# A change to a kernel

A Trainium2 kernel in raw Bass. Each change is traced through the code before it is run; then its result is given, and at the end why.

## The inputs

From the reference program:

~~~python
kernel_name = 'mk_dlrm_tower_d1_rec_r8_3e640b'
~~~

The reference program's inputs, by name, type and shape:

~~~text
dense_ctx: float32 [2048, 16]
ids: int32 [2048, 32]
tbl_0: float32 [1250, 64]
tbl_1: float32 [1250, 64]
tbl_2: float32 [1000, 64]
tbl_3: float32 [12500, 64]
tbl_4: float32 [125000, 64]
tbl_5: float32 [1250, 64]
tbl_6: float32 [1000, 64]
tbl_7: float32 [1250, 64]
tbl_8: float32 [1250, 64]
tbl_9: float32 [125000, 64]
tbl_10: float32 [1000, 64]
tbl_11: float32 [12500, 64]
tbl_12: float32 [1000, 64]
tbl_13: float32 [1000, 64]
tbl_14: float32 [125000, 64]
tbl_15: float32 [1000, 64]
tbl_16: float32 [1000, 64]
tbl_17: float32 [12500, 64]
tbl_18: float32 [1250, 64]
tbl_19: float32 [1000, 64]
tbl_20: float32 [12500, 64]
tbl_21: float32 [1000, 64]
tbl_22: float32 [1250, 64]
tbl_23: float32 [1000, 64]
tbl_24: float32 [1000, 64]
tbl_25: float32 [1000, 64]
tbl_26: float32 [1250, 64]
tbl_27: float32 [1250, 64]
tbl_28: float32 [12500, 64]
tbl_29: float32 [12500, 64]
tbl_30: float32 [1000, 64]
tbl_31: float32 [1000, 64]
W_top1: float32 [512, 512]
b_top1: float32 [512]
W_top2: float32 [512, 256]
b_top2: float32 [256]
W_top3: float32 [256, 1]
L0_rec_kernel: float32 [64, 496, 64]
~~~

## The kernel

This version passes the check below.

~~~python
from contextlib import ExitStack
import numpy as np
import concourse.bass as bass
from concourse import mybir
F32 = mybir.dt.float32
F32R = mybir.dt.float32r
I32 = mybir.dt.int32
U32 = mybir.dt.uint32
ALU = mybir.AluOpType
ACT = mybir.ActivationFunctionType
BATCH, FIELDS, DIM, DENSE = 2048, 32, 64, 16
H1, H2 = 512, 256
PAIRS = FIELDS * (FIELDS - 1) // 2
PHASES = FIELDS // 2
N = 256
SUBS = N // 128
TILES = BATCH // N
K_COLS = PAIRS * DIM
PIECE = 1024
PIECES = K_COLS // PIECE
K_LOADS = (PIECES + 1) // 2
Z_BLOCKS = (PAIRS + DENSE) // 128
H1_BLOCKS, H2_BLOCKS = H1 // 128, H2 // 128
MLP_STEPS = H1_BLOCKS + H2_BLOCKS + 1
MLP_AT = {n + 1: n for n in range(MLP_STEPS)}
STAGE_SLOTS = 8
MOVING_SLOTS = 4
T_SLOTS = 2
PROD_SLOTS = 4
SUM_LAG = 3
K_SLOTS = 3
def plan():
    k_order, at = [], {}
    for m in range(PHASES):
        at[(2 * m, 2 * m + 1)] = len(k_order) * DIM
        k_order.append((2 * m, 2 * m + 1))
        for k in ([m - 1] if m % 2 else []) + list(range(m - m % 2)):
            for c in (2 * m, 2 * m + 1):
                for r in (2 * k, 2 * k + 1):
                    at[(r, c)] = len(k_order) * DIM
                    k_order.append((r, c))
    items = []
    for m in range(PHASES):
        if m % 2:
            chunks = [(at[(2 * m - 2, c)], 2 * DIM, c) for c in (2 * m, 2 * m + 1)]
            chunks += [(at[(2 * n, 2 * n + 1)], DIM, 2 * n + 1) for n in (m - 1, m)]
            items.append({"m": m, "k": m - 1, "tail": m // 2, "chunks": chunks})
        for k in range(0, m - 1, 2):
            chunks = [(at[(2 * kk, c)], 2 * DIM, c) for kk in (k, k + 1) for c in (2 * m, 2 * m + 1)]
            items.append({"m": m, "k": k, "tail": None, "chunks": chunks})
    def pair_row(r, c):
        return r * (FIELDS - 1) - r * (r - 1) // 2 + c - r - 1
    z_rows = [None] * (PAIRS + DENSE)
    per_block = len(items) // Z_BLOCKS
    for i, item in enumerate(items):
        for q, (_, columns, c) in enumerate(item["chunks"]):
            row = 128 * (i // per_block) + 32 * q + 2 * (i % per_block)
            if columns == DIM:
                z_rows[row] = pair_row(c - 1, c)
                z_rows[row + 1] = PAIRS + 2 * item["tail"] + q - 2
            else:
                k = item["k"] + (q // 2 if item["tail"] is None else 0)
                z_rows[row] = pair_row(2 * k, c)
                z_rows[row + 1] = pair_row(2 * k + 1, c)
    assert sorted(z_rows) == list(range(PAIRS + DENSE))
    return [pair_row(r, c) for r, c in k_order], items, z_rows
HALVES = (slice(0, 64), slice(64, 128))
K_ORDER, ITEM_LIST, Z_ROWS = plan()
ITEMS = len(ITEM_LIST)
ITEMS_PER_BLOCK = ITEMS // Z_BLOCKS
FIRST_ITEM = [next(i for i, x in enumerate(ITEM_LIST) if x["m"] >= m) for m in range(PHASES)]
LAST_ITEM = [max(i for i, x in enumerate(ITEM_LIST) if m in {c // 2 for _, _, c in x["chunks"]})
             for m in range(PHASES)]
LAST_USE = [max(i for i, x in enumerate(ITEM_LIST) if k in (x["k"], x["k"] + 1))
            for k in range(PHASES)]
TAIL_ITEM = [i for i, x in enumerate(ITEM_LIST) if x["tail"] is not None]
EARLY = 4
PREPARE = {i: [] for i in range(ITEMS + 1)}
for _p in range(EARLY, PHASES):
    PREPARE[max(LAST_ITEM[_p - MOVING_SLOTS] + 1, FIRST_ITEM[_p] - 6, _p - 3)].append((0, _p))
for _p in range(EARLY - 1):
    PREPARE[FIRST_ITEM[PHASES - 1] + 2 + _p].append((1, _p))
PREPARE[ITEMS].append((1, EARLY - 1))
def last_piece(i):
    return max(col + width - 1 for col, width, _ in ITEM_LIST[i]["chunks"]) // PIECE
K_FIRST = 8
K_LEAD = 20
K_AT = {i: [] for i in range(ITEMS)}
for _piece in range(K_FIRST, PIECES):
    _first = next(i for i in range(ITEMS) if last_piece(i) >= _piece)
    K_AT[max(0, _first - K_LEAD)].append(_piece)
def wait_count(engine, semaphore, count):
    if isinstance(count, int) and count <= 0:
        return
    engine.wait_ge(semaphore, count)
def dlrm_tower(nc, ids, tables, kernel, w1, b1, w2, b2, w3, dense, sel_in, ident_in, y_out):
    ctx = ExitStack()
    with ctx:
        def sb(name, shape, dt=F32):
            return ctx.enter_context(nc.sbuf_tensor(name, shape, dt))
        def sem(name):
            return ctx.enter_context(nc.semaphore(name))
        k_halves = sb("k_halves", [128, K_COLS], F32R)
        stage = sb("stage", [128, STAGE_SLOTS, SUBS, 2 * DIM])
        e_t = sb("e_t", [128, PHASES, N])
        moving = sb("moving", [128, MOVING_SLOTS, 2, 2, N], F32R)
        prod = sb("prod", [128, PROD_SLOTS, 4, N])
        k_raw = sb("k_raw", [128, K_SLOTS, PIECE])
        w1_sb = k_raw[:, 0:2, :].rearrange("p a (b n) -> p (a b) n", n=H1)
        w2_sb = k_raw[:, 2, :].rearrange("p (b n) -> p b n", n=H2)
        z_sb = sb("z_sb", [128, Z_BLOCKS, N])
        h1_sb = sb("h1_sb", [128, H1_BLOCKS, N])
        y_sb = h1_sb[0:1, 0, :]
        h2_sb = sb("h2_sb", [128, H2_BLOCKS, N])
        w3_sb = sb("w3_sb", [128, H2_BLOCKS])
        b1_sb = sb("b1_sb", [128, H1_BLOCKS])
        b2_sb = sb("b2_sb", [128, H2_BLOCKS])
        sel = sb("sel", [128, 62])
        ident = sb("ident", [128, 128])
        idx = sb("idx", [128, 2, 32], I32)
        t_ps = ctx.enter_context(nc.psum_tensor("t_ps", [128, T_SLOTS, 4, N], F32))
        z_ps = ctx.enter_context(nc.psum_tensor("z_ps", [128, 2, 512], F32))
        e_ps = ctx.enter_context(nc.psum_tensor("e_ps", [128, 512], F32))
        mlp_ps = ctx.enter_context(nc.psum_tensor("mlp_ps", [128, 512], F32))
        ident_loaded = sem("ident_loaded")
        sel_loaded = sem("sel_loaded")
        mlp_weights_loaded = sem("mlp_weights_loaded")
        k_loaded = [sem(f"k_loaded{s}") for s in range(K_SLOTS)]
        k_rounded = sem("k_rounded")
        k_prepared = sem("k_prepared")
        idx_loaded = [sem(f"idx_loaded{h}") for h in range(2)]
        gathered = [sem(f"gathered{s}") for s in range(STAGE_SLOTS)]
        transposed = sem("transposed")
        upper_ready = sem("upper_ready")
        lower_ready = sem("lower_ready")
        moving_ready = sem("moving_ready")
        dense_loaded = [sem(f"dense_loaded{s}") for s in range(2)]
        half_formed = sem("half_formed")
        half_multiplied = sem("half_multiplied")
        item_summed = sem("item_summed")
        z_stored = sem("z_stored")
        mlp_formed = sem("mlp_formed")
        mlp_stored = sem("mlp_stored")
        y_written = sem("y_written")
        slots_granted = sem("slots_granted")
        def all_tiles(engine, tile):
            tile(0, True, False)
            with engine.Fori(1, TILES - 1) as t:
                tile(t, False, False)
            tile(TILES - 1, False, True)
        block = ctx.enter_context(nc.Block())
        @block.gpsimd
        def _(pool):
            half_pairs = PHASES // 2
            def load_idx(t, half):
                for s in range(STAGE_SLOTS):
                    wait_count(pool, gathered[s], (t * 2 + half - 1) * 64)
                pool.dma_start(idx[:, half, :], ids[t, half]).then_inc(idx_loaded[half], 16)
            def tile(t, first, last):
                for p in range(PHASES):
                    half = p // half_pairs
                    if p % half_pairs == 0:
                        pool.wait_ge(idx_loaded[half], (t + 1) * 16)
                    wait_count(pool, transposed, t * PHASES + p - STAGE_SLOTS + 1)
                    pool.sem_inc(slots_granted, 1)
                    for field in range(2):
                        for sub in range(SUBS):
                            column = (p % half_pairs) * 4 + 2 * field + sub
                            pool.indirect_dma_start(
                                stage[:, p % STAGE_SLOTS, sub, field * DIM:(field + 1) * DIM], None,
                                tables[2 * p + field],
                                bass.IndirectOffsetOnAxis(
                                    ap=idx[:, half, column:column + 1].bitcast(U32), axis=0),
                            ).then_inc(gathered[p % STAGE_SLOTS], 16)
                    if p == half_pairs - 1:
                        load_idx(t, 1)
                    if p == PHASES - 1 and not last:
                        load_idx(t + 1, 0)
            load_idx(0, 0)
            all_tiles(pool, tile)
        @block.sync
        def _(sp):
            def load_k(load):
                if load >= K_SLOTS:
                    sp.wait_ge(k_prepared, 2 * (load - K_SLOTS + 1))
                partitions = 128 if 2 * load + 1 < PIECES else 64
                sp.dma_start(k_raw[0:partitions, load % K_SLOTS, :], kernel[load, 0:partitions]
                             ).then_inc(k_loaded[load % K_SLOTS], 16)
            def after_piece(piece):
                if piece % 2 and piece // 2 + K_SLOTS < K_LOADS:
                    load_k(piece // 2 + K_SLOTS)
                if piece == PIECES - 1:
                    sp.wait_ge(k_prepared, PIECES)
                    for to, source in ((w1_sb, w1), (w2_sb, w2), (w3_sb[:], w3), (b1_sb[:], b1),
                                       (b2_sb[:], b2)):
                        sp.dma_start(to, source).then_inc(mlp_weights_loaded, 16)
            def load_dense(t, tail):
                i = TAIL_ITEM[tail]
                wait_count(sp, item_summed, t * ITEMS + i - PROD_SLOTS + 1)
                sp.dma_start(prod[DIM:DIM + 1, i % PROD_SLOTS, 2:4, :], dense[t, tail]
                             ).then_inc(dense_loaded[tail % 2], 16)
            def tile(t, first, last):
                for i in range(ITEMS):
                    if first:
                        for piece in K_AT[i]:
                            after_piece(piece)
                    if i + 1 in TAIL_ITEM:
                        load_dense(t, TAIL_ITEM.index(i + 1))
                if not last:
                    load_dense(t + 1, 0)
            sp.dma_start(ident[:], ident_in).then_inc(ident_loaded, 16)
            load_k(0)
            load_k(1)
            sp.dma_start(sel[:], sel_in).then_inc(sel_loaded, 16)
            load_k(2)
            load_dense(0, 0)
            for piece in range(K_FIRST):
                after_piece(piece)
            all_tiles(sp, tile)
        @block.tensor
        def _(pe):
            def transpose_pair(t, p):
                g = t * PHASES + p
                uses = 2 * t + p // STAGE_SLOTS + 1
                pe.wait_ge(gathered[p % STAGE_SLOTS], uses * 64)
                wait_count(pe, upper_ready, g)
                for sub in range(SUBS):
                    last = nc.tensor.transpose(e_ps[:, sub * 128:(sub + 1) * 128],
                                               stage[:, p % STAGE_SLOTS, sub, :], ident[:])
                last.then_inc(transposed, 1)
            def form(t, i, first):
                item = ITEM_LIST[i]
                if first:
                    pe.wait_ge(k_prepared, last_piece(i) + 1)
                pe.wait_ge(moving_ready, t * PHASES + item["m"] + 1)
                for q, (col, width, c) in enumerate(item["chunks"]):
                    if q % 2 == 0:
                        wait_count(pe, half_multiplied, 2 * (t * ITEMS + i - T_SLOTS) + q // 2 + 1)
                    for half in range(2):
                        last = nc.tensor.matmul(
                            t_ps[0:width, i % T_SLOTS, q, :], k_halves[:, col:col + width],
                            moving[:, (c // 2) % MOVING_SLOTS, c % 2, half, :],
                            start=(half == 0), stop=(half == 1))
                    if q % 2:
                        last.then_inc(half_formed, 1)
            def sum_item(t, i):
                item = ITEM_LIST[i]
                blk, s = divmod(i, ITEMS_PER_BLOCK)
                pe.wait_ge(half_multiplied, 2 * (t * ITEMS + i + 1))
                if item["tail"] is not None:
                    tail = item["tail"]
                    pe.wait_ge(dense_loaded[tail % 2], (t * (len(TAIL_ITEM) // 2) + tail // 2 + 1) * 16)
                if s == 0:
                    wait_count(pe, z_stored, t * Z_BLOCKS + blk - 1)
                for q, (_, width, _) in enumerate(item["chunks"]):
                    rows = 128 if width == 2 * DIM else DIM + 1
                    last = nc.tensor.matmul(
                        z_ps[32 * q:32 * q + 32, blk % 2, 0:N], sel[0:rows, 30 - 2 * s:62 - 2 * s],
                        prod[0:rows, i % PROD_SLOTS, q, :],
                        start=(s == 0), stop=(s == ITEMS_PER_BLOCK - 1))
                last.then_inc(item_summed, 1)
            def sum_two(t, i, first):
                if i >= 0:
                    sum_item(t, i)
                    sum_item(t, i + 1)
                elif not first:
                    sum_item(t - 1, ITEMS + i)
                    sum_item(t - 1, ITEMS + i + 1)
            def mlp_step(t, n):
                if n == 0:
                    pe.wait_ge(mlp_weights_loaded, 5 * 16)
                    pe.wait_ge(z_stored, (t + 1) * Z_BLOCKS)
                else:
                    pe.wait_ge(mlp_stored, t * MLP_STEPS + n)
                if n < H1_BLOCKS:
                    out, source, blocks = mlp_ps[:, 0:N], z_sb, Z_BLOCKS
                    weights = w1_sb[:, :, n * 128:(n + 1) * 128]
                elif n < MLP_STEPS - 1:
                    j = n - H1_BLOCKS
                    out, source, blocks = mlp_ps[:, 0:N], h1_sb, H1_BLOCKS
                    weights = w2_sb[:, :, j * 128:(j + 1) * 128]
                else:
                    out, source, blocks = mlp_ps[0:1, 0:N], h2_sb, H2_BLOCKS
                    weights = w3_sb[:].unsqueeze(2)
                for b in range(blocks):
                    last = nc.tensor.matmul(out, weights[:, b, :], source[:, b, :], start=(b == 0),
                                            stop=(b == blocks - 1))
                last.then_inc(mlp_formed, 1)
            def tile(t, first, last):
                for i in range(ITEMS + 1):
                    for ahead, p in PREPARE[i]:
                        if not (last and ahead):
                            transpose_pair(t + ahead, p)
                    if i < ITEMS:
                        form(t, i, first)
                        if i == 0:
                            sum_two(t, -2, first)
                        elif i % 2 and i > 1:
                            sum_two(t, i - SUM_LAG, first)
                        if i in MLP_AT and not first:
                            mlp_step(t - 1, MLP_AT[i])
            pe.wait_ge(ident_loaded, 16)
            for p in range(EARLY):
                transpose_pair(0, p)
            pe.wait_ge(sel_loaded, 16)
            all_tiles(pe, tile)
            sum_two(TILES, -2, False)
            for n in range(MLP_STEPS):
                mlp_step(TILES - 1, n)
        @block.vector
        def _(dve):
            def k_lower(piece):
                dve.wait_ge(k_rounded, piece + 1)
                here, there = HALVES[piece % 2], HALVES[1 - piece % 2]
                cols = slice(piece * PIECE, (piece + 1) * PIECE)
                nc.vector.tensor_tensor(k_halves[there, cols], k_raw[here, piece // 2 % K_SLOTS, :],
                                        k_halves[here, cols], ALU.subtract).then_inc(k_prepared, 1)
            def e_lower(t, p):
                dve.wait_ge(upper_ready, t * PHASES + p + 1)
                for field, here in enumerate(HALVES):
                    done = nc.vector.tensor_tensor(
                        moving[here, p % MOVING_SLOTS, field, 1, :], e_t[here, p, :],
                        moving[here, p % MOVING_SLOTS, field, 0, :], ALU.subtract)
                done.then_inc(lower_ready, 1)
            def multiply(t, i):
                item = ITEM_LIST[i]
                k, slot, target = item["k"], i % T_SLOTS, prod[:, i % PROD_SLOTS]
                wait_count(dve, item_summed, t * ITEMS + i - PROD_SLOTS + 1)
                for h in range(2):
                    dve.wait_ge(half_formed, 2 * (t * ITEMS + i) + h + 1)
                    if h == 0 or item["tail"] is None:
                        nc.vector.tensor_tensor(
                            target[:, 2 * h:2 * h + 2, :], t_ps[:, slot, 2 * h:2 * h + 2, :],
                            e_t[:, k + h:k + h + 1, :].to_broadcast([128, 2, N]), ALU.mult
                        ).then_inc(half_multiplied, 1)
                    else:
                        nc.vector.tensor_tensor(
                            target[0:DIM, 2:4, :], t_ps[0:DIM, slot, 2:4, :], e_t[0:DIM, k:k + 2, :],
                            ALU.mult).then_inc(half_multiplied, 1)
            def tile(t, first, last):
                for i in range(ITEMS + 1):
                    if i < ITEMS:
                        if first:
                            for piece in K_AT[i]:
                                k_lower(piece)
                        multiply(t, i)
                    for ahead, p in PREPARE[i]:
                        if not (last and ahead):
                            e_lower(t + ahead, p)
            for p in range(EARLY):
                for piece in range(p * K_FIRST // EARLY, (p + 1) * K_FIRST // EARLY):
                    k_lower(piece)
                e_lower(0, p)
            all_tiles(dve, tile)
        @block.scalar
        def _(act):
            def k_upper(piece):
                load = piece // 2
                act.wait_ge(k_loaded[load % K_SLOTS], (load // K_SLOTS + 1) * 16)
                here = HALVES[piece % 2]
                nc.scalar.copy(k_halves[here, piece * PIECE:(piece + 1) * PIECE],
                               k_raw[here, load % K_SLOTS, :]).then_inc(k_rounded, 1)
            def e_upper(t, p):
                act.wait_ge(transposed, t * PHASES + p + 1)
                if not isinstance(t, int) or t > 0:
                    act.wait_ge(half_multiplied, 2 * ((t - 1) * ITEMS + LAST_USE[p] + 1))
                nc.scalar.copy(e_t[:, p, :], e_ps[:, 0:N])
                before = t if p >= MOVING_SLOTS else t - 1
                wait_count(act, half_formed, 2 * (before * ITEMS + LAST_ITEM[p - MOVING_SLOTS] + 1))
                for field, here in enumerate(HALVES):
                    done = nc.scalar.copy(moving[here, p % MOVING_SLOTS, field, 0, :],
                                          e_ps[here, 0:N])
                done.then_inc(upper_ready, 1)
            def e_across(t, p):
                act.wait_ge(lower_ready, t * PHASES + p + 1)
                for field, here in enumerate(HALVES):
                    done = nc.scalar.copy(moving[HALVES[1 - field], p % MOVING_SLOTS, field],
                                          moving[here, p % MOVING_SLOTS, field])
                done.then_inc(moving_ready, 1)
            def store_z(t, blk):
                act.wait_ge(item_summed, t * ITEMS + (blk + 1) * ITEMS_PER_BLOCK)
                nc.scalar.copy(z_sb[:, blk, :], z_ps[:, blk % 2, 0:N]).then_inc(z_stored, 1)
            def mlp_step(t, n):
                act.wait_ge(mlp_formed, t * MLP_STEPS + n + 1)
                if n < H1_BLOCKS:
                    nc.scalar.activation(h1_sb[:, n, :], mlp_ps[:, 0:N], ACT.Relu,
                                         bias=b1_sb[:, n:n + 1]).then_inc(mlp_stored, 1)
                elif n < MLP_STEPS - 1:
                    j = n - H1_BLOCKS
                    nc.scalar.activation(h2_sb[:, j, :], mlp_ps[:, 0:N], ACT.Relu,
                                         bias=b2_sb[:, j:j + 1]).then_inc(mlp_stored, 1)
                else:
                    nc.scalar.copy(y_sb, mlp_ps[0:1, 0:N]).then_inc(mlp_stored, 1)
                    act.wait_ge(mlp_stored, (t + 1) * MLP_STEPS)
                    act.dma_start(y_out[t], y_sb).then_inc(y_written, 16)
            def tile(t, first, last):
                for i in range(ITEMS + 1):
                    if first and i < ITEMS:
                        for piece in K_AT[i]:
                            k_upper(piece)
                    for ahead, p in PREPARE[i]:
                        if not (last and ahead):
                            e_upper(t + ahead, p)
                            e_across(t + ahead, p)
                    blk, s = divmod(i - SUM_LAG + 1, ITEMS_PER_BLOCK)
                    if s == 0 and blk > 0:
                        store_z(t, blk - 1)
                    if i == 0 and not first:
                        store_z(t - 1, Z_BLOCKS - 1)
                    if i in MLP_AT and not first:
                        mlp_step(t - 1, MLP_AT[i])
                if not first:
                    act.wait_ge(y_written, t * 16)
            for p in range(EARLY):
                for piece in range(p * K_FIRST // EARLY, (p + 1) * K_FIRST // EARLY):
                    k_upper(piece)
                e_upper(0, p)
                e_across(0, p)
            all_tiles(act, tile)
            store_z(TILES - 1, Z_BLOCKS - 1)
            for n in range(MLP_STEPS):
                mlp_step(TILES - 1, n)
            act.wait_ge(y_written, TILES * 16)
def kernel(**inputs):
    import concourse.bacc as bacc
    from concourse.bass_utils import run_bass_kernel_spmd
    nc = bacc.Bacc("TRN2", target_bir_lowering=False, num_devices=1)
    arrays = {}
    def give(name, array):
        array = np.ascontiguousarray(array)
        arrays[name] = array
        return nc.dram_tensor(name, array.shape, mybir.dt.from_np(array.dtype),
                              kind="ExternalInput").ap()
    ids = np.asarray(inputs["ids"]).reshape(TILES, SUBS, 128, 2, PHASES // 2, 2)
    ids = give("ids_in", ids.transpose(0, 3, 2, 4, 5, 1).reshape(TILES, 2, 128, 32))
    tables = [give(f"table_{f}", inputs[f"tbl_{f}"]) for f in range(FIELDS)]
    k = np.asarray(inputs["L0_rec_kernel"])[:, K_ORDER, :].reshape(DIM, PIECES, PIECE)
    k = np.concatenate([k, k[:, :2 * K_LOADS - PIECES]], axis=1).transpose(1, 0, 2)
    k = give("kernel_in", k.reshape(K_LOADS, 2 * DIM, PIECE))
    w1 = give("w1_in", np.asarray(inputs["W_top1"])[Z_ROWS].reshape(Z_BLOCKS, 128, H1).transpose(1, 0, 2))
    b1 = give("b1_in", np.asarray(inputs["b_top1"]).reshape(H1_BLOCKS, 128).T)
    w2 = give("w2_in", np.asarray(inputs["W_top2"]).reshape(H1_BLOCKS, 128, H2).transpose(1, 0, 2))
    b2 = give("b2_in", np.asarray(inputs["b_top2"]).reshape(H2_BLOCKS, 128).T)
    w3 = give("w3_in", np.asarray(inputs["W_top3"]).reshape(H2_BLOCKS, 128).T)
    dense = np.asarray(inputs["dense_ctx"]).reshape(TILES, N, DENSE // 2, 2)
    dense = give("dense_in", dense.transpose(0, 2, 3, 1).reshape(TILES, DENSE // 2, 1, 2, N))
    sel = np.zeros((128, 62), np.float32)
    sel[0:64, 30] = 1.0
    sel[64:128, 31] = 1.0
    sel = give("sel_in", sel)
    ident = give("ident_in", np.eye(128, dtype=np.float32))
    y = nc.dram_tensor("y_out", (TILES, 1, N), F32, kind="ExternalOutput").ap()
    dlrm_tower(nc, ids, tables, k, w1, b1, w2, b2, w3, dense, sel, ident, y)
    result = run_bass_kernel_spmd(nc, [arrays], core_ids=[0])
    return result.results[0]["y_out"].reshape(BATCH, 1)
~~~

## The check

Each version is built for the chip and then run in the instruction-level simulator with its race detector on. The run must end, and the outputs must be finite and agree with the reference within bounds. A version can fail by a data race, a semaphore race, a deadlock, NaN or inf, wrong values, a read of memory that it has not written, or a refusal by the build. The simulator fills memory that was never written with NaN and refuses most reads of bytes that still belong to an earlier tile.

## Change 1, to the kernel above

~~~diff
--- before.py
+++ after.py
@@ -81,14 +81,29 @@
 for _p in range(EARLY - 1):
     PREPARE[FIRST_ITEM[PHASES - 1] + 2 + _p].append((1, _p))
 PREPARE[ITEMS].append((1, EARLY - 1))
+FIRST_EARLY = 2
+PREPARE_FIRST = {i: [x for x in PREPARE[i] if x[0]] for i in range(ITEMS + 1)}
+for _p in range(FIRST_EARLY, PHASES):
+    PREPARE_FIRST[max(LAST_ITEM[_p - MOVING_SLOTS] + 1 if _p >= MOVING_SLOTS else 0,
+                      FIRST_ITEM[_p] - min(6, max(0, _p - 6)))].insert(0, (0, _p))
 def last_piece(i):
     return max(col + width - 1 for col, width, _ in ITEM_LIST[i]["chunks"]) // PIECE
-K_FIRST = 8
-K_LEAD = 20
-K_AT = {i: [] for i in range(ITEMS)}
-for _piece in range(K_FIRST, PIECES):
+K_LEAD = 10
+K_AHEAD = 2
+K_EARLY = {-2: 2, -1: 3, 0: 2, 1: 2, 3: 1, 5: 1}
+K_LOWER_AT = {i: [] for i in range(-2, ITEMS)}
+_place = [i for i, n in K_EARLY.items() for _ in range(n)]
+for _piece in range(len(_place), PIECES):
     _first = next(i for i in range(ITEMS) if last_piece(i) >= _piece)
-    K_AT[max(0, _first - K_LEAD)].append(_piece)
+    _place.append(max(_place[-1], _first - K_LEAD))
+K_UPPER_AT = {i: [] for i in range(-2, ITEMS)}
+for _piece in range(PIECES):
+    K_LOWER_AT[_place[_piece]].append(_piece)
+    K_UPPER_AT[_place[max(0, _piece - K_AHEAD)]].append(_piece)
+POOL_PIECES = {8 + n: piece for n, piece in enumerate(range(12, PIECES, 3))}
+def prepared_by(engine, piece):
+    pool = sum(p <= piece for p in POOL_PIECES.values())
+    return pool if engine == "pool" else piece + 1 - pool
 def wait_count(engine, semaphore, count):
     if isinstance(count, int) and count <= 0:
         return
@@ -127,7 +142,8 @@
         mlp_weights_loaded = sem("mlp_weights_loaded")
         k_loaded = [sem(f"k_loaded{s}") for s in range(K_SLOTS)]
         k_rounded = sem("k_rounded")
-        k_prepared = sem("k_prepared")
+        k_prepared = {
+            "dve": sem("k_prepared_dve"), "pool": sem("k_prepared_pool")}
         idx_loaded = [sem(f"idx_loaded{h}") for h in range(2)]
         gathered = [sem(f"gathered{s}") for s in range(STAGE_SLOTS)]
         transposed = sem("transposed")
@@ -148,6 +164,15 @@
             with engine.Fori(1, TILES - 1) as t:
                 tile(t, False, False)
             tile(TILES - 1, False, True)
+        def wait_for_k(engine, piece):
+            for by in k_prepared:
+                wait_count(engine, k_prepared[by], prepared_by(by, piece))
+        def k_lower(engine, tensor_tensor, by, piece):
+            engine.wait_ge(k_rounded, piece + 1)
+            here, there = HALVES[piece % 2], HALVES[1 - piece % 2]
+            cols = slice(piece * PIECE, (piece + 1) * PIECE)
+            tensor_tensor(k_halves[there, cols], k_raw[here, piece // 2 % K_SLOTS, :],
+                          k_halves[here, cols], ALU.subtract).then_inc(k_prepared[by], 1)
         block = ctx.enter_context(nc.Block())
         @block.gpsimd
         def _(pool):
@@ -174,6 +199,8 @@
                             ).then_inc(gathered[p % STAGE_SLOTS], 16)
                     if p == half_pairs - 1:
                         load_idx(t, 1)
+                    if first and p in POOL_PIECES:
+                        k_lower(pool, nc.gpsimd.tensor_tensor, "pool", POOL_PIECES[p])
                     if p == PHASES - 1 and not last:
                         load_idx(t + 1, 0)
             load_idx(0, 0)
@@ -182,7 +209,7 @@
         def _(sp):
             def load_k(load):
                 if load >= K_SLOTS:
-                    sp.wait_ge(k_prepared, 2 * (load - K_SLOTS + 1))
+                    wait_for_k(sp, 2 * (load - K_SLOTS) + 1)
                 partitions = 128 if 2 * load + 1 < PIECES else 64
                 sp.dma_start(k_raw[0:partitions, load % K_SLOTS, :], kernel[load, 0:partitions]
                              ).then_inc(k_loaded[load % K_SLOTS], 16)
@@ -190,7 +217,7 @@
                 if piece % 2 and piece // 2 + K_SLOTS < K_LOADS:
                     load_k(piece // 2 + K_SLOTS)
                 if piece == PIECES - 1:
-                    sp.wait_ge(k_prepared, PIECES)
+                    wait_for_k(sp, piece)
                     for to, source in ((w1_sb, w1), (w2_sb, w2), (w3_sb[:], w3), (b1_sb[:], b1),
                                        (b2_sb[:], b2)):
                         sp.dma_start(to, source).then_inc(mlp_weights_loaded, 16)
@@ -202,7 +229,7 @@
             def tile(t, first, last):
                 for i in range(ITEMS):
                     if first:
-                        for piece in K_AT[i]:
+                        for piece in K_LOWER_AT[i]:
                             after_piece(piece)
                     if i + 1 in TAIL_ITEM:
                         load_dense(t, TAIL_ITEM.index(i + 1))
@@ -214,7 +241,7 @@
             sp.dma_start(sel[:], sel_in).then_inc(sel_loaded, 16)
             load_k(2)
             load_dense(0, 0)
-            for piece in range(K_FIRST):
+            for piece in K_LOWER_AT[-2] + K_LOWER_AT[-1]:
                 after_piece(piece)
             all_tiles(sp, tile)
         @block.tensor
@@ -231,7 +258,7 @@
             def form(t, i, first):
                 item = ITEM_LIST[i]
                 if first:
-                    pe.wait_ge(k_prepared, last_piece(i) + 1)
+                    wait_for_k(pe, last_piece(i))
                 pe.wait_ge(moving_ready, t * PHASES + item["m"] + 1)
                 for q, (col, width, c) in enumerate(item["chunks"]):
                     if q % 2 == 0:
@@ -288,7 +315,7 @@
                 last.then_inc(mlp_formed, 1)
             def tile(t, first, last):
                 for i in range(ITEMS + 1):
-                    for ahead, p in PREPARE[i]:
+                    for ahead, p in (PREPARE_FIRST if first else PREPARE)[i]:
                         if not (last and ahead):
                             transpose_pair(t + ahead, p)
                     if i < ITEMS:
@@ -300,7 +327,7 @@
                         if i in MLP_AT and not first:
                             mlp_step(t - 1, MLP_AT[i])
             pe.wait_ge(ident_loaded, 16)
-            for p in range(EARLY):
+            for p in range(FIRST_EARLY):
                 transpose_pair(0, p)
             pe.wait_ge(sel_loaded, 16)
             all_tiles(pe, tile)
@@ -309,12 +336,6 @@
                 mlp_step(TILES - 1, n)
         @block.vector
         def _(dve):
-            def k_lower(piece):
-                dve.wait_ge(k_rounded, piece + 1)
-                here, there = HALVES[piece % 2], HALVES[1 - piece % 2]
-                cols = slice(piece * PIECE, (piece + 1) * PIECE)
-                nc.vector.tensor_tensor(k_halves[there, cols], k_raw[here, piece // 2 % K_SLOTS, :],
-                                        k_halves[here, cols], ALU.subtract).then_inc(k_prepared, 1)
             def e_lower(t, p):
                 dve.wait_ge(upper_ready, t * PHASES + p + 1)
                 for field, here in enumerate(HALVES):
@@ -337,19 +358,25 @@
                         nc.vector.tensor_tensor(
                             target[0:DIM, 2:4, :], t_ps[0:DIM, slot, 2:4, :], e_t[0:DIM, k:k + 2, :],
                             ALU.mult).then_inc(half_multiplied, 1)
+            def prepare(t, i, first, last):
+                for ahead, p in (PREPARE_FIRST if first else PREPARE)[i]:
+                    if not (last and ahead):
+                        e_lower(t + ahead, p)
             def tile(t, first, last):
-                for i in range(ITEMS + 1):
-                    if i < ITEMS:
-                        if first:
-                            for piece in K_AT[i]:
-                                k_lower(piece)
-                        multiply(t, i)
-                    for ahead, p in PREPARE[i]:
-                        if not (last and ahead):
-                            e_lower(t + ahead, p)
-            for p in range(EARLY):
-                for piece in range(p * K_FIRST // EARLY, (p + 1) * K_FIRST // EARLY):
-                    k_lower(piece)
+                for i in range(ITEMS):
+                    if first:
+                        prepare(t, i, first, last)
+                    multiply(t, i)
+                    if first:
+                        for piece in K_LOWER_AT[i]:
+                            if piece not in POOL_PIECES.values():
+                                k_lower(dve, nc.vector.tensor_tensor, "dve", piece)
+                    else:
+                        prepare(t, i, first, last)
+                prepare(t, ITEMS, first, last)
+            for p in range(FIRST_EARLY):
+                for piece in K_LOWER_AT[p - FIRST_EARLY]:
+                    k_lower(dve, nc.vector.tensor_tensor, "dve", piece)
                 e_lower(0, p)
             all_tiles(dve, tile)
         @block.scalar
@@ -395,13 +422,13 @@
                     act.dma_start(y_out[t], y_sb).then_inc(y_written, 16)
             def tile(t, first, last):
                 for i in range(ITEMS + 1):
-                    if first and i < ITEMS:
-                        for piece in K_AT[i]:
-                            k_upper(piece)
-                    for ahead, p in PREPARE[i]:
+                    for ahead, p in (PREPARE_FIRST if first else PREPARE)[i]:
                         if not (last and ahead):
                             e_upper(t + ahead, p)
                             e_across(t + ahead, p)
+                    if first and i < ITEMS:
+                        for piece in K_UPPER_AT[i]:
+                            k_upper(piece)
                     blk, s = divmod(i - SUM_LAG + 1, ITEMS_PER_BLOCK)
                     if s == 0 and blk > 0:
                         store_z(t, blk - 1)
@@ -411,8 +438,8 @@
                         mlp_step(t - 1, MLP_AT[i])
                 if not first:
                     act.wait_ge(y_written, t * 16)
-            for p in range(EARLY):
-                for piece in range(p * K_FIRST // EARLY, (p + 1) * K_FIRST // EARLY):
+            for p in range(FIRST_EARLY):
+                for piece in K_UPPER_AT[p - FIRST_EARLY]:
                     k_upper(piece)
                 e_upper(0, p)
                 e_across(0, p)
~~~

### Trace

1. The hunks, in order.
- Constants: `FIRST_EARLY = 2`, `PREPARE_FIRST` for tile 0, `K_LOWER_AT`/`K_UPPER_AT` for the k pieces, `POOL_PIECES`, `prepared_by`.
- Semaphores: `k_prepared` becomes one for the Vector engine and one for GpSimd.
- Helpers: `wait_for_k`; a shared `k_lower`, writing `k_halves` from `k_raw`.
- GpSimd: calls `k_lower` after the gathers of phases 8 to 14 in tile 0.
- Sync: `load_k` and the weight loads use `wait_for_k`; `after_piece` follows `K_LOWER_AT`.
- TensorE: `form` uses `wait_for_k`; tile 0 follows `PREPARE_FIRST`.
- Vector: old `k_lower` removed; in tile 0 `prepare` precedes `multiply` and k pieces follow it.
- Scalar: `e_upper`/`e_across` precede `k_upper`; uppers follow `K_UPPER_AT`.

2. Schedule numbers. There are 64 items; FIRST_ITEM for m = 1 to 8 is 0, 1, 2, 4, 6, 9, 12, 16, then 20, 25, 30, 36, 42, 49, 56. LAST_ITEM for m = 0 to 11 is 0, 0, 2, 3, 6, 8, 12, 15, 20, 24, 30, 35. `PREPARE_FIRST` then puts p = 2 to 15 at items 1, 2, 4, 6, 9, 11, 14, 17, 21, 25, 30, 36, 43, 50. Next-tile phases 0, 1, 2 sit at 58, 59, 60 and 3 at 64. Every p sits no later than its first item, and in phase order.

3. Can tile 0 prepare stall against `multiply`? At item 1 ACT's `e_upper(0,2)` waits `transposed` 3; TensorE gives that after `form(0)`, which needs `moving_ready` 2 from the two early phases. At item 4, p = 4 waits `half_formed` 2, from item 0. At item 50, p = 15 waits LAST_ITEM[11] = 35, already formed. Of the multiplies, `form(i-1)` waits only for that of item i-3. The Vector engine runs `e_lower` before `multiply(i)`, and all it needs comes from earlier items, so no cycle.

4. Is a `moving` slot or `e_t` overwritten early? The slot wait in `e_upper` is unchanged and precedes the first `moving` write. For the next tile, p = 0 at item 58 needs `half_multiplied` for LAST_USE[0] = 57; Vector has issued multiply(57) before prepare at 58. For p = 2 at 60 the last use is 58. `e_ps` is guarded by `wait_count(pe, upper_ready, g)`. These close.

5. Places of k pieces. `_place` is -2, -2, -1, -1, -1, 0, 0, 1, 1, 3, 5 for pieces 0 to 10. Then 11 at 13, 12 at 15, 13 at 17, 14 at 19, 15 at 21, 16 at 23, 17 at 25, 18 at 27, and on to 28 at 48, 29 at 50, 30 at 52. Uppers go two pieces earlier: 0 to 3 at -2, 4 to 6 at -1, 7 and 8 at 0, 9 and 10 at 1, 11 at 3, 12 at 5, 13 at 13, 14 at 15, 15 at 17, 18 at 23, 30 at 48. Each piece appears once in each list, in ascending order, so `k_rounded >= piece + 1` is right.

6. Does upper-ahead stall on the three `k_raw` slots? Upper 6 (load 3) at -1 needs pieces 0, 1 lowered; Vector does them before `e_lower(0,0)`, and Sync issues that load in `after_piece(1)`. Upper 8 (load 4) at 0 needs 2, 3, done at -1. Upper 10 (load 5) at 1 needs 4, 5; Vector lowers 5 after multiply(0). Upper 12 (load 6) at 5 needs 6, 7, done by item 1. Upper 18 (load 9) at 23 needs 12 and 13: GpSimd and item 17. Upper 30 (load 15) at 48 needs 24 and 25: GpSimd and item 41. Sync's `load_dense` at i = 19 waits `item_summed` 17, met by TensorE at its item 19, before the next load is needed. No cycle.

7. Does GpSimd's in-order queue withhold a gather? The map is 8→12, 9→15, 10→18, 11→21, 12→24, 13→27, 14→30. After phase 9 it waits upper 15 (ACT item 17); gather 10 is needed at 21. After 10 it waits upper 18 (23); gather 11 is needed at 25. After 11, upper 21 (29); gather 12 at 30. After 12, upper 24 (35); gather 13 at 36. After 13, upper 27 (41); gather 14 at 43. After 14, upper 30 (48); gather 15 at 50. Each wait ends one ACT item or more before the gather is required; the tightest are 29/30 and 35/36. ACT 17 does `e_upper(0,9)` first, and gather 9 is issued before GpSimd's wait. This closes, narrowly.

8. Are the split counts right? For piece 12 `prepared_by` gives pool 1, dve 12; for 13, pool 1 and dve 13; for 30, pool 7 and dve 24. Each engine lowers its own pieces in ascending order with increments of 1, so a count names an exact set. TensorE's form(25) waits pool 1 and dve 12, covering columns through piece 12. Zero counts are skipped by `wait_count`. No semaphore has two incrementing engines.

9. Memory order on `k_raw` and `k_halves`. GpSimd waits `k_rounded`, after ACT has read the raw half and written the upper half. Reload waits for both pieces of the old load through `wait_for_k(sp, 2 * (load - K_SLOTS) + 1)`. For load 9 that is piece 13, hence pool 1, dve 13. The weights overlay `k_raw` only after piece 30, pool 7 and dve 24. GpSimd cores need not be aligned with each other, but the Trainium skill's GPSIMD page says an instruction completes when all eight cores are done, so the increment covers the write; consecutive lowerings touch different columns.

10. Legality of the new operand. All three operands are in SBUF; GpSimd touches no PSUM. Inputs share one partition half and the output is in the other, e.g. piece 12 reads 0–63 and writes 64–127. The skill says each core works on its native 16 partitions for `tensor_tensor`, which makes this move across halves doubtful on GpSimd. It states no refusal of differing output starts, however, and the code has no line that settles it; this stays an open risk, for build or values. FP32R rounding on the output is likewise requested by the tile's dtype, with nothing printed against it.

11. Remaining places. The `sel_loaded` wait still precedes any `sum_item`. Later tiles keep multiply-then-prepare, with `prepare(t, ITEMS, ...)` after the loop. `store_z` at 18 waits sums through item 15, which TensorE issues at its item 17. Dense rows and `z_ps` banks keep their waits.

12. Weighing. No cycle, unordered pair or wrong count follows from the printed lines. The riskiest new access is GpSimd's write to `k_halves[there, cols]`, ordered before its readers by `wait_for_k` and after its inputs by `engine.wait_ge(k_rounded, piece + 1)`. The residual doubt is its cross-half partitions. The forecast is a pass.

Verdict before the run: it passes the check (chance of passing: 80 in 100).

### Result

The version failed with a data race.

~~~text
RaceCondition: Serialization hazard (Pool instruction with Q7 core 0 reading SBUF partitions 64-79 then Pool instruction with Q7 core 4 reading SBUF partitions 64-79): the earlier instruction is Pool instruction #49 and engine Pool is only synchronized with Pool instructions through #4 when the current instruction issues; two Q7 cores both reading, or both writing, the same 16 SBUF partitions at the same time can corrupt data and hang the Pool engine (seen on trn2 hardware). Make the Pool engine wait for the earlier instruction's completion before it issues the current one.
Earlier instruction:
I-191 :  PL TensorTensor wait:S[k_rounded]>=16 out=[dt.float32r@k_halves_set+15360:[[31744, 64], [1, 1024]]] in=[dt.float32@k_raw_set+197632:[[3072, 64], [1, 1024]], dt.float32r@k_halves_set+2046976:[[31744, 64], [1, 1024]]] op=AluOpType.subtract  update:S[k_prepared_pool]++1
Current instruction:
I-196 :  PL DMACopy out=[dt.float32@stage_set+512:[[2048, 128], [1, 64]]] in=[dt.float32@table_20_set:[[64, 12500], [1, 64]], dt.uint32@idx_set+40:[[64, 128], [1, 1]], R[Pool_last_index_194]] queue=qPoolDynamic mode=Copy oob_is_err=True cce_op=AluOpType.bypass single_packet=False ant_dge_precooked=False  update:S[gathered2]+=16
~~~

## Trying a fix

The earlier instruction is GpSimd's lowering of piece 15: `wait:S[k_rounded]>=16`. An odd piece reads partitions 64-127, and cores are counted from the operand's start, so core 0 reads 64-79. The current instruction is a phase 10 gather from `table_20`; its index column starts at partition 0, so core 4 reads 64-79. Between them stands only `wait_count(pool, transposed, ...)`, count 3, which says nothing of the lowering. The added call under `if first and p in POOL_PIECES` set this off. Steps 9 and 10 considered completion and halves, but no wait on Pool. Pieces 21 and 27 have the same slip before phases 12 and 14. Pool must wait for its own completion count before the next gather. A wait beside the call serves every listed piece and keeps the split.

~~~diff
--- before.py
+++ after.py
@@ -202,4 +202,5 @@
                     if first and p in POOL_PIECES:
                         k_lower(pool, nc.gpsimd.tensor_tensor, "pool", POOL_PIECES[p])
+                        pool.wait_ge(k_prepared["pool"], prepared_by("pool", POOL_PIECES[p]))
                     if p == PHASES - 1 and not last:
                         load_idx(t + 1, 0)
~~~

The counts run from 1 to 7, each reached by the lowering just issued, so the wait adds no cycle and every later gather follows that completion. In the other direction, an odd piece follows gathers: its `k_rounded` wait comes after ACT's copy of that phase, hence after `gathered`, and piece 15 got past the check there. The risk is a later fault that this one hid, in values or in the reordered tile 0. A pass is likely. Chance of passing: 83 in 100.

The patched version passed the check.

The run confirms that a wait on each lowering's completion clears the reported hazard and that no second fault shows; the patched version was not run on a chip. It cures the fault and keeps all of the change. What it gives up is the overlap of a lowering with the next gathers, also after even pieces, which this hazard did not require. "Between them stands only" leaves out `pool.sem_inc(slots_granted, 1)`, which waits for nothing.

## Why change 1 failed

Two Q7 cores must not both read, or both write, the same 16 partitions at once; this comes from the message. That a Pool instruction does not hold back the next one comes from the Trainium skill's GPSIMD page. Before the change this queue held no compute, and its gathers all took index columns from partition 0. A chip can be harmed: the hazard is real on trn2.

The trace in hindsight. Step 9 went wrong. It granted that "GpSimd cores need not be aligned with each other", then closed on "consecutive lowerings touch different columns". It compared lowerings only with each other, and relied on a completion increment on which GpSimd itself did not wait. The next gathers read `idx[:, half, column:column + 1]` over all partitions.

Step 10 worked only piece 12, an even one reading 0–63, where the native map and the count from the operand's start agree for the inputs. An odd piece through `HALVES[piece % 2]` does not fit that map. Its doubt about moving data across halves met no refusal, and the patched version keeps that move.

Step 7 walked the same queue but asked only whether a gather comes late. Step 12 is false where it finds no unordered pair: a lowering of an odd piece and the gather after it are one. Steps 5 and 8 hold for the piece places and split counts at the points recounted.

To carry over. When compute is added to a GpSimd queue, number the Q7 cores from each operand's start partition. For each pair of Pool instructions, indirect gathers included, check whether two different cores both read, or both write, the same 16 partitions. Where they do, the later instruction needs a wait or an explicit drain that orders it after the earlier one's completion.
